# A change to a kernel

A Trainium2 kernel in raw Bass. Each change is traced through the code before it is run; then its result is given, and at the end why.

## The inputs

The reference program's inputs, by name, type and shape:

~~~text
L0_attn_x: float32 [8, 1024, 128]
L0_attn_Wq: float32 [128, 128]
L0_attn_bq: float32 [128]
L0_attn_Wk: float32 [128, 128]
L0_attn_bk: float32 [128]
L0_attn_Wv: float32 [128, 128]
L0_attn_bv: float32 [128]
L0_attn_Wo: float32 [128, 128]
L0_attn_bo: float32 [128]
L0_ffn_Wg: float32 [8, 128]
L0_ffn_W1: float32 [8, 512, 128]
L0_ffn_b1: float32 [8, 512]
L0_ffn_Wo: float32 [128, 256]
L0_ffn_bo: float32 [128]
L1_attn_Wq: float32 [128, 128]
L1_attn_bq: float32 [128]
L1_attn_Wk: float32 [128, 128]
L1_attn_bk: float32 [128]
L1_attn_Wv: float32 [128, 128]
L1_attn_bv: float32 [128]
L1_attn_Wo: float32 [128, 128]
L1_attn_norm_w: float32 [8]
L1_ffn_shared_w1: float32 [512, 128]
L1_ffn_shared_b1: float32 [512]
L1_ffn_shared_w2: float32 [128, 512]
L1_ffn_shared_b2: float32 [128]
L1_ffn_router_w: float32 [8, 128]
L1_ffn_router_b: float32 [8]
L1_ffn_spec_w1: float32 [8, 512, 128]
L1_ffn_spec_b1: float32 [8, 512]
L1_ffn_spec_w2: float32 [8, 128, 512]
L1_ffn_spec_b2: float32 [8, 128]
~~~

## The kernel

This version passes the check below. Parts that the changes do not touch are left out, as marked.

~~~python
import itertools
from contextlib import ExitStack
import concourse.bass as bass
from concourse import mybir
from concourse.alu_op_type import AluOpType as ALU
P = 128
D = 128
SEQS, SEQ = 8, 1024
TOKENS = SEQS * SEQ
T = SEQ // P
H, DH = 16, 8
E = 8
FF = 512
ROWS = 256
UNROLL = 4
REGION = TOKENS + ROWS
ROUTED = 2 * TOKENS // ROWS + E
# ... lines 18 to 21 left out
DUMMY = E * REGION
X1_SHARED = DUMMY + ROWS
XW = D + 2
YROWS = 2 * TOKENS
NDIFF = 5
C_IDENT, C_BLOCK, C_PREFIX, C_STATE = 0, 128, 256, 384
C_SHIFT = C_STATE + NDIFF * 32
C_HEAD = C_SHIFT + 4 * 128
# ... lines 30 to 34 left out
C_JOB = C_SIN + T * DH
C_TOKEN = C_JOB + ROUTED
C_PAD = C_TOKEN + TOKENS // P
JOBS = (ROUTED, ROUTED + SHARED)
NC_COLS = C_PAD + ROWS // P
R_QKV0, R_O0, R_QKV1, R_GATE = 0, 384, 512, 896
NR_COLS = R_GATE + E
EPS = 1e-5
def program(nc, x_in, consts, bias_row, w_attn0, w_attn1, w_gate, w_out0, w_exp0, w_exp1, b_out0, b_out1,
            norm_w, out, xs, ys):
    fp32, bf16, i32 = mybir.dt.float32, mybir.dt.bfloat16, mybir.dt.int32
    f32r = mybir.dt.float32r
    ACT, AX = mybir.ActivationFunctionType, mybir.AxisListType
    def flat(a):
        return a.rearrange("p a d -> p (a d)")
    def at(i, n):
        return slice(i, i + n) if isinstance(i, int) else bass.DynSlice(i, n)
    with ExitStack() as ctx:
        def sb(name, shape, dt=fp32):
            return ctx.enter_context(nc.sbuf_tensor(name, shape, dt))
        def sem(name):
            return ctx.enter_context(nc.semaphore(name))
        X = sb("X", [P, SEQS * T, D])
        K = sb("K", [P, NC_COLS])
        WA = [sb(f"WA{n}", [P, 4 * D]) for n in range(2)]
        WG = [sb(f"WG{n}", [P, E]) for n in range(2)]
# ... lines 61 to 63 left out
        ones16 = sb("ones16", [P, P], bf16)
        gains = sb("gains", [P, T * SEQS, 2])
        carry = [sb(f"carry{n}", [P, E]) for n in range(2)]
# ... lines 67 to 72 left out
        ident = K[:, C_IDENT:C_IDENT + P]
        block = K[:, C_BLOCK:C_BLOCK + P]
        xn = sb("xn", [P, T, D])
        xnT = sb("xnT", [P, T * P])
        qk = sb("qk", [P, T, 2 * D])
# ... lines 78 to 84 stand in the diff
        rs = sb("rs", [P, 3, 2 * T])
        mx = sb("mx", [P, 2, 2 * H])
        den = sb("den", [P, T, H])
# ... lines 88 to 94 stand in the diff
        stds = sb("stds", [P, 2, 2])
        bn1 = sb("bn1", [P, 2, 6])
        bn2 = sb("bn2", [P, 2, 6])
# ... lines 98 to 134 left out
        banks = [ctx.enter_context(nc.psum_tensor(f"bank{n}", [P, 512], fp32)) for n in range(8)]
# ... lines 136 to 144 left out
        def s(name):
            if name not in S:
                S[name] = sem(name)
# ... lines 148 to 155 stand in the diff
                     "a1_p a1_mask2 a1_sums a1_scopy a1_idx2 "
                     "a1_scat0 a1_scat1 a1_scat2 a1_scat3 a1_scat4 a1_scat5 a1_scat6 a1_scat7 "
# ... lines 158 to 160 left out
        for n in range(2):
            for name in "table pads".split():
                s(f"{name}{n}")
            for name in ("xt cols h sig act y ysb st", "xt cols h act y ysb st")[n].split():
                for u in range(2):
                    s(f"b{n}_{name}{u}")
            for m in range(UNROLL):
                for name in "x w spot".split():
                    s(f"b{n}_{name}{m}")
# ... lines 170 to 188 stand in the diff
            word, n = words[eng is not nc.vector], next(spots)
            eng.wait_ge(signal, value)
            eng.tensor_tensor(word[:, n:n + 1], word[:, 0:1], word[:, 0:1], ALU.add)
        LAST = (JOBS[0] // UNROLL - 1, JOBS[1] // UNROLL - 1)
        LEAD = (0, AHEAD // UNROLL)
        TAIL = JOBS[1] // UNROLL - BEHIND // UNROLL
        def every_group(eng, n, run):
# ... lines 196 to 200 left out
            else:
                run(1)
                with eng.Fori(2, TAIL) as i:
                    run(i)
                for i in range(TAIL, LAST[1] + 1):
                    run(i)
        def natural(n, i):
# ... lines 208 to 217 stand in the diff
            return (i, m + 1) if m + 1 < UNROLL else (i + 1, 0)
        def before(i, m):
            return (i, m - 1) if m > 0 else (i - 1, UNROLL - 1)
        def wait_earlier(eng, signal, value):
            if not isinstance(value, int) or value > 0:
                eng.wait_ge(signal, value)
# ... lines 224 to 237 left out
        def need(eng, signal, i, n, each=1, more=0):
            value = each * (T * i + n) + more
            wait_earlier(eng, signal, min(value, each * TOKENS // P) if isinstance(value, int) else value)
        def need_apart(eng, signal, i, n, each=1):
            value = each * (T * i + n)
            if not isinstance(value, int):
                wait_apart(eng, signal, value, settle=False)
            elif value > 0:
                eng.wait_ge(signal, value)
# ... lines 247 to 263 stand in the diff
            v.tensor_reduce(lr[:, 0, :], gates, AX.X, ALU.max)
            v.drain()
            v.tensor_tensor(tmp, gates, spread(lr[:, 0, :]), ALU.subtract).then_inc(dmax, 1)
            beside(0)
            v.wait_ge(p_ready, i + 1)
            v.tensor_reduce(lr[:, 1, :], prob, AX.X, ALU.add)
            v.scalar_tensor_tensor(tmp, prob, 1.0, rank, ALU.is_equal, ALU.mult)
            v.drain()
            v.tensor_reduce(lr[:, 3, :], tmp, AX.X, ALU.max)
# ... lines 273 to 279 stand in the diff
            beside(3)
            v.drain()
            v.tensor_reduce(lr[:, 2, :], pos, AX.X, ALU.max)
            beside(4)
# ... lines 284 to 301 left out
            v.tensor_tensor(mask16[:, :, :], hot1, hot2, ALU.add).then_inc(mask, 1)
            beside(9)
            v.drain()
            beside(10)
# ... lines 306 to 315 stand in the diff
            v.drain()
            v.tensor_reduce(lr[:, 4, :], hot1, AX.X, ALU.add)
# ... lines 318 to 327 stand in the diff
        def make_table(v, n):
            cnt, til, cum, gap = (lr[:, k, :] for k in range(4))
            whole = lr[:, 4, :].bitcast(i32)
            jobs = K[0:1, C_JOB:C_JOB + ROUTED]
# ... lines 332 to 359 left out
            v.tensor_tensor(table[n][:, :], jw[:, 2, :], jw[:, 0, :], ALU.add).then_inc(s(f"table{n}"), 1)
# ... lines 361 to 365 left out
        tiles = range(T)
        @block_.sync
        def _(sp):
            def load_x(b):
                sp.dma_start(X[:, T * b:T * (b + 1), :], x_in[b * SEQ:(b + 1) * SEQ, :]
                             .rearrange("(t p) d -> p t d", p=P)).then_inc(s("a0_x"), 16)
# ... lines 372 to 374 left out
            sp.dma_start(K[:, :], consts).then_inc(s("const_in"), 16)
            sp.dma_start(WA[0][:, :], w_attn0).then_inc(s("w_in"), 16)
            sp.dma_start(WA[1][:, :], w_attn1).then_inc(s("w_in"), 16)
            for n in range(2):
                sp.dma_start(WG[n][:, :], w_gate[n]).then_inc(s("w_in"), 16)
# ... lines 380 to 387 left out
            for b in range(1, SEQS):
                sp.wait_ge(s("a0_x"), 16 * b)
# ... lines 390 to 403 left out
            def load_rows(n, i, m, row):
# ... lines 405 to 408 left out
                own = slice(1, D + 1) if natural(n, i) else slice(0, XW)
# ... lines 410 to 433 left out
            def body(i):
                def step(r, stage):
                    def load_got(i, t):
                        need(sp, s("a1_ln1"), i, t - T + 1)
                        sp.dma_start(got[:, t, :, :].rearrange("p c d -> p (c d)"),
                                     ys[0][at(2 * (SEQ * i + P * t), 2 * P), :].rearrange("(p c) d -> p (c d)", c=2))\
                            .then_inc(s(f"got{t}"), 16)
                    def store(i, t):
                        need(sp, s("a1_ln2"), i, t + 1)
                        sp.dma_start(xs[1][at(X1_SHARED + SEQ * i + P * t, P), 1:D + 1], xn2[:, t, 1:D + 1])\
                            .then_inc(s(f"a1_nat{t % 4}"), 16)
                    stage(8, load_got)
                    stage(-3, store)
                stream(i, step)
            each_body(sp, body)
            sp.wait_ge(s("setup_done"), 1)
            for m in range(4):
                sp.wait_ge(s(f"a1_nat{m}"), 16 * SEQS * T // 4)
# ... lines 452 to 469 left out
            def store_pair(p):
                sp.wait_ge(s("c_sum"), p + 1)
                sp.dma_start(out[ROWS * p:ROWS * (p + 1), :].rearrange("(t p) d -> p t d", p=P),
                             X[:, 2 * p:2 * p + 2, :]).then_inc(s("c_store"), 16)
            brought = stored = 0
            for step in range(BEHIND):
# ... lines 476 to 479 left out
                else:
                    done = pairs_done(step - 4)
# ... lines 482 to 493 left out
        def _(g):
            g.memset(vpad[:, :, :, :].rearrange("p t g c -> p (t g c)"), 0.0)
            g.memset(words[1][:, :], 0.0)
            g.memset(pads[:, :, :], 0.0)
            g.drain()
# ... lines 499 to 510 stand in the diff
                        return
                    for m in range(UNROLL):
                        u = m % 2
                        wait_apart(g, s(f"b{n}_ysb{u}"), use(i, m) + 1, settle=(m == 0))
                        for a_ in range(ROWS // P):
                            g.indirect_dma_start(ys[n], bass.IndirectOffsetOnAxis(spot[m][:, a_:a_ + 1], 0),
# ... lines 517 to 525 stand in the diff
            def body(i):
                def step(r, stage):
                    def causal(i, t):
                        need_apart(g, s("a1_sqr"), i, t + 1)
                        all_scores = score[:, t % 2, :, :, :].rearrange("p a b c -> p (a b) c")
                        g.affine_select(out=all_scores, in_=all_scores, compare_op=ALU.is_ge, fill=0.0, base=0,
                                        pattern=[[0, H], [1, P]], channel_multiplier=-1)\
                            .then_inc(s("a1_mask"), 1)
                    def scatter_tile(i, t):
                        need_apart(g, s("a1_idx2"), i, t + 1)
                        g.tensor_copy(xn2[:, t, 0:1], K[:, at(C_TOKEN + T * i + t, 1)])
                        g.drain()
                        for c in range(2):
                            g.indirect_dma_start(xs[1], bass.IndirectOffsetOnAxis(idx[:, t, c:c + 1], 0),
                                                 xn2[:, t, 0:XW], None).then_inc(s(f"a1_scat{t}"), 16)
                    stage(0, causal)
                    stage(-8, scatter_tile)
                stream(i, step)
# ... lines 544 to 546 left out
        def _(a):
            def experts(n):
                def act_group(i):
                    for m in range(UNROLL):
                        k, u = use(i, m), m % 2
                        for half in range(2):
# ... lines 553 to 555 left out
                            a.wait_ge(s(f"b{n}_h{u}"), 2 * k + half + 1)
# ... lines 557 to 560 left out
                            for c in range(2):
                                cc = 2 * half + c
                                bias = WT[m][:, FF + cc:FF + cc + 1]
                                if n == 0:
                                    last_ = a.activation(SG[u][:, c, :], hp[:, c, :], ACT.Sigmoid, bias=bias)
                                else:
# ... lines 567 to 597 stand in the diff
                return a.activation(dst, src, ACT.Copy)
            def body(i):
                def step(r, stage):
                    def roots():
                        if not isinstance(i, int) or 0 <= T * i + r + 7 < TOKENS // P + 9:
# ... lines 603 to 646 left out
                    def copy_split(side):
                        def work(i, t):
                            need(a, s("a1_splitT_ps"), i, t, 2, side + 1)
                            for hh in range(4 if side == 0 else 0):
                                rows = slice(32 * hh, 32 * hh + 32)
# ... lines 652 to 683 left out
            a.activation(gains[:, :, 1], behind[:, :], ACT.Exp).then_inc(s("a1_p"), 1)
            experts(1)
        @block_.vector
        def _(v):
# ... lines 688 to 710 left out
            v.tensor_copy(prefix16[:, :], K[:, C_PREFIX:C_PREFIX + P]).then_inc(s("setup_done"), 1)
# ... lines 712 to 717 left out
            for c in range(2):
                v.tensor_tensor(rS[:, :, :, c], sin[:, :, :, c],
                                ws[:, :, 1 - c].unsqueeze(1).broadcast_to([P, T, 4]), ALU.mult)
            v.wait_ge(s("bias_rows"), 48)
# ... lines 722 to 791 stand in the diff
                    else:
# ... lines 793 to 811 stand in the diff
                    v.wait_ge(s(f"b{n}_y{u}"), k + 1)
                    sent = min(k - 2 * LEAD[n], JOBS[0] // 2) if isinstance(k, int) else k - 2 * LEAD[n]
# ... lines 814 to 818 left out
                    if natural(n, i):
                        pair = UNROLL * i + m if i < LEAD[n] else AHEAD + UNROLL * (i - TAIL) + m
                        rows = X[:, 2 * pair:2 * pair + 2, :]
                        v.drain()
                        v.tensor_tensor(rows, rows, YT[u][:, :, :], ALU.add)
                def aim(i, m):
# ... lines 825 to 827 left out
                    v.scalar_tensor_tensor(spot[m][:, :], XT[m][:, :, D + 1], WT[m][:, (FF + 4, 2 * FF + 4)[n]:(FF + 5, 2 * FF + 5)[n]],
                                           XT[m][:, :, 0], ALU.not_equal, ALU.add).then_inc(s(f"b{n}_spot{m}"), 1)
                def gate(i, m):
# ... lines 831 to 834 left out
                    for c in range(2):
                        last = v.scalar_tensor_tensor(HT[u][:, c, :], hp[:, c, :], WT[m][:, FF + c:FF + c + 1],
# ... lines 837 to 868 left out
            def scale_gains():
                v.wait_ge(s("a1_p"), 1)
                odds, first = gains[:, :, 1], gains[:, :, 0]
# ... lines 872 to 876 left out
            def add_routed(p):
                v.wait_ge(s(f"got{p % 8}"), 16 * (SEQS + p // 8 + 1))
                v.drain()
                for c in range(2):
                    for a_ in range(2):
                        t = 2 * p + a_
                        done = v.scalar_tensor_tensor(X[:, t, :], got_pair(p)[:, a_, c, :], gains[:, t, c:c + 1], X[:, t, :],
# ... lines 884 to 898 left out
            def body(i):
                def step(r, stage):
# ... lines 901 to 908 left out
                    def add_expert(c):
                        def work(i, t):
# ... lines 911 to 915 left out
                    def stats1(i, t):
                        v.bn_stats(bn1[:, t % 2, :], row(i, t))
# ... lines 918 to 941 left out
                    def turn(i, t):
# ... lines 943 to 971 left out
                    def low(i, t):
                        need(v, s("a1_high"), i, t + 1)
                        for side in range(2):
                            if side == 0:
                                dst, hi = split[:, 0, :, 1:4:2, :], split[:, 0, :, 0:3:2, :]
                            else:
                                dst, hi = split[:, 1, :, 2:4, :], split[:, 1, :, 0:2, :]
                            x = heads_of(qk[:, t, D * side:D * side + D]).unsqueeze(2).broadcast_to([P, H, 2, DH])
                            last = v.tensor_tensor(dst, x, hi, ALU.subtract)
# ... lines 981 to 989 left out
                    def add_attention(i, t):
                        need(v, s("a1_o"), i, t + 1)
                        v.tensor_tensor(row(i, t), row(i, t), banks[6][:, P:2 * P], ALU.add)\
                            .then_inc(s("a1_x1"), 1)
                    def stats2(i, t):
                        v.bn_stats(bn2[:, t % 2, :], row(i, t))
# ... lines 996 to 1040 left out
                def normalise2(i, t):
                    wait_earlier(v, s(f"a1_nat{t % 4}"), 16 * (2 * i + t // 4))
                    wait_earlier(v, s(f"a1_scat{t}"), 32 * i)
                    v.tensor_scalar(xn2[:, t, 1:D + 1], flat(X[:, at(T * i + t, 1), :]), moments[:, (t + 1) % 2, 1, 0:1],
                                    recs[:, 0, 1:2],
                                    ALU.subtract, ALU.mult).then_inc(s("a1_ln2"), 1)
# ... lines 1047 to 1070 left out
                def keep_rows(i, t):
                    wait_earlier(v, s(f"a1_scat{t}"), 32 * i)
                    v.tensor_copy(idx[:, t, :], rows1[:, :]).then_inc(s("a1_idx2"), 1)
                stream(i, step)
            each_body(v, body)
            make_table(v, 1)
# ... lines 1077 to 1094 stand in the diff
                for t in range(T - 1):
                    pe.matmul(pos[:, t + 1:T, :], ones16[:, :],
# ... lines 1097 to 1103 stand in the diff
                def flip(i, m):
                    k, u = use(i, m), m % 2
                    pe.wait_ge(s(f"b{n}_x{m}"), 16 * (i + 1))
# ... lines 1107 to 1133 left out
                def pe_group(i):
                    first, last = (isinstance(i, int) and i == at_ for at_ in (0, LAST[n]))
# ... lines 1136 to 1144 left out
                        down(i, UNROLL - 1)
                every_group(pe, n, pe_group)
            pe.wait_ge(s("const_in"), 16)
# ... lines 1148 to 1205 stand in the diff
                    def scores(i, t):
                        need(pe, s("a1_splitT"), i, t + 1, 2)
# ... lines 1208 to 1217 left out
                    def mix(i, t):
# ... lines 1219 to 1228 left out
                        for d in range(NDIFF if t > 0 else 0):
                            for g in range(4):
                                own = slice(32 * g, 32 * g + 32)
# ... lines 1232 to 1259 left out
                    def project(i, t):
# ... lines 1261 to 1265 left out
                    def flip_x1(i, t):
                        need(pe, s("a1_ln1"), i, t + 1)
                        need(pe, s("a1_sqr"), i, t - 4)
                        pe.transpose(banks[2][:, 0:P], xn[:, t, :], ident).then_inc(s("a1_t1"), 1)
# ... lines 1270 to 1317 left out
def constants():
# ... lines 1319 to 1331 left out
    def rows(a):
# ... lines 1333 to 1342 left out
def kernel(**inputs):
# ... lines 1344 to 1381 left out
    xs = [nc.dram_tensor(f"xs{n}", (DUMMY + ROWS + n * TOKENS, XW), fp32, kind="Internal").ap() for n in range(2)]
# ... lines 1383 to 1386 left out
~~~

## The check

Each version is built for the chip and then run in the instruction-level simulator with its race detector on. The run must end, and the outputs must be finite and agree with the reference within bounds. A version can fail by a data race, a semaphore race, a deadlock, NaN or inf, wrong values, a read of memory that it has not written, or a refusal by the build. The simulator fills memory that was never written with NaN and refuses most reads of bytes that still belong to an earlier tile. The race detector takes semaphore waits and drains, with what follows from them, as order. Queue order serves between TensorE's matmuls and transposes, except in the row-tile case below; on another engine it does not order a compute instruction's write after an earlier compute instruction's read, whatever the distance. It also counts as data races, when nothing orders them, two engines on one PSUM bank and 32-partition quadrant, reads included; two matmuls from different row tiles of one tiling mode into one bank and quadrant; and two Pool instructions in which different Q7 cores both read or both write the same 16 partitions, the cores being counted from each operand's start partition. A wait on an engine's compute instruction covers its earlier compute instructions. Most reads of SBUF or PSUM bytes last written under another tensor's name are refused, padding included.

## Change 1, to the kernel above

~~~diff
--- before.py
+++ after.py
@@ -78,7 +78,7 @@
         val = sb("val", [P, T, D + 1])
         qT = sb("qT", [P, T * P])
         y = sb("y", [P, T, D])
-        xn2 = sb("xn2", [P, T, XW + 1])
+        xn2 = sb("xn2", [P, 2 * T, XW + 1])
         kvm = sb("kvm", [P, D + H])
         stats = sb("stats", [P, 2 * T, 6])
         mv = sb("mv", [P, 2 * T, 2])
@@ -88,7 +88,7 @@
         lg = sb("lg", [P, 6, T, E])
         lr = sb("lr", [P, 8, T])
         mask16 = sb("mask16", [P, T, E], bf16)
-        idx = sb("idx", [P, T, 2], i32)
+        idx = sb("idx", [P, 2 * T, 2], i32)
         gcur = sb("gcur", [P, T, 2])
         got = sb("got", [P, T, 2, D])
         moments = sb("moments", [P, 2, 2, 2])
@@ -148,8 +148,8 @@
             return S[name]
         for name in ("const_in w_in bias_in bias_split bias_rows setup_done zeroed "
                      "a0_x a0_ln1 a0_t1 a0_xT a0_qkv a0_qsub a0_v a0_exp a0_t2 a0_qT a0_kv a0_kvm "
-                     "a0_num a0_y a0_t3 a0_yT a0_o a0_x1 a0_ln2 a0_t4 a0_x2T a0_gate a0_dmax "
-                     "a0_p a0_mask a0_pre a0_idx a0_scat "
+                     "a0_num a0_y a0_t3 a0_yT a0_o a0_ln2 a0_t4 a0_x2T a0_gate a0_dmax "
+                     "a0_p a0_mask a0_pre a0_idx a0_scat0 a0_scat1 "
                      "a1_mv a1_std a1_ln1 a1_t1 a1_xT a1_qkv a1_qv a1_hsum a1_hstd a1_rope a1_high a1_plain "
                      "a1_qT a1_ph a1_feat a1_split a1_splitT_ps a1_splitT a1_prod a1_qk a1_sqr a1_mask a1_z "
                      "a1_zT a1_st a1_state a1_o a1_x1 a1_var2 a1_ln2 a1_t4 a1_x2T a1_gate a1_gcopy "
@@ -170,19 +170,6 @@
         words = [sb(f"word{n}", [1, 128]) for n in range(2)]
         spots = itertools.count(1)
         block_ = ctx.enter_context(nc.Block())
-        def rsqrt(v, work):
-            r, a, t = work[:, 0], work[:, 1], work[:, 2]
-            v.tensor_scalar(r.bitcast(i32), a.bitcast(i32), 1, None, ALU.logical_shift_right)
-            v.drain()
-            v.tensor_scalar(r.bitcast(i32), r.bitcast(i32), -1.0, float(0x5F3759DF), ALU.mult, ALU.add)
-            for _ in range(3):
-                v.drain()
-                v.scalar_tensor_tensor(t, r, -0.5, r, ALU.mult, ALU.mult)
-                v.drain()
-                v.tensor_tensor(t, t, a, ALU.mult)
-                v.drain()
-                v.scalar_tensor_tensor(r, t, 1.5, r, ALU.add, ALU.mult)
-            v.drain()
         def wait_apart(eng, signal, value, settle=True):
             if settle:
                 eng.drain()
@@ -208,10 +195,6 @@
             return n == 1 and isinstance(i, int) and (0 <= i < LEAD[1] or i >= TAIL)
         def pairs_done(step):
             return 0 if step < 5 else min((step - 4) * PAIRS // (BEHIND - 5), AHEAD + step, PAIRS - 1)
-        def each_sequence(eng, run):
-            run(0)
-            with eng.Fori(1, SEQS) as i:
-                run(i)
         def use(i, m):
             return 2 * i + m // 2
         def after(i, m):
@@ -247,17 +230,15 @@
         def values_of(t):
             return vpad[:, t, :, :].rearrange("p g (h c) -> p g h c", c=40)[:, :, :, 0:DH]
         def scattered(n):
-            return [(s("a0_scat"), 32 * T)] if n == 0 else [(s(f"a1_scat{t}"), 32) for t in tiles]
-        def each_pair(eng, body):
-            body(-1, False, True)
-            body(0, True, True)
-            with eng.Fori(1, SEQS - 1) as i:
-                body(i, True, True)
-            body(SEQS - 1, True, False)
+            return [(s(f"a0_scat{u}"), 16 * T) for u in range(2)] if n == 0 else [(s(f"a1_scat{t}"), 32) for t in tiles]
+        def passes(body):
+            for i in range(-2, SEQS + 1):
+                body(i, i + 2 < SEQS, 0 <= i + 1 < SEQS, 0 <= i < SEQS, 0 <= i - 1 < SEQS)
         def spread(a):
             return a.unsqueeze(2).broadcast_to([P, T, E])
         rank = K[:, C_RANK:C_RANK + E].unsqueeze(1).broadcast_to([P, T, E])
         def routing(v, i, gates, beside):
+            turn = T * (i % 2)
             dmax, p_ready, mask, pre, idx_ready = (s(f"a0_{k}") for k in ("dmax", "p", "mask", "pre", "idx"))
             prob, hot1, hot2, pos, tmp = (lg[:, k] for k in range(5))
             v.wait_ge(s("a0_gate"), i + 1)
@@ -273,7 +254,7 @@
             beside(1)
             v.drain()
             v.tensor_tensor(hot1, rank, spread(lr[:, 3, :]), ALU.is_equal)
-            v.tensor_copy(xn2[:, :, D + 1], lr[:, 3, :])
+            v.tensor_copy(xn2[:, turn:turn + T, D + 1], lr[:, 3, :])
             beside(2)
             v.drain()
             v.scalar_tensor_tensor(pos, hot1, -2.0, prob, ALU.mult, ALU.add)
@@ -306,10 +287,10 @@
             v.drain()
             beside(11)
             v.wait_ge(pre, i + 1)
-            v.tensor_tensor(pos, banks[7][:, 256:256 + T * E].rearrange("p (t e) -> p t e", e=E),
+            v.tensor_tensor(pos, banks[6][:, 352:352 + T * E].rearrange("p (t e) -> p t e", e=E),
                             carry[0][:, :].unsqueeze(1).broadcast_to([P, T, E]), ALU.add)
             v.drain()
-            v.tensor_tensor(carry[0][:, :], carry[0][:, :], banks[7][:, 320:320 + E], ALU.add)
+            v.tensor_tensor(carry[0][:, :], carry[0][:, :], banks[6][:, 416:416 + E], ALU.add)
             v.tensor_tensor(hot1, hot1, pos, ALU.mult)
             v.tensor_tensor(hot2, hot2, pos, ALU.mult)
             beside(12)
@@ -318,10 +299,8 @@
             v.tensor_reduce(lr[:, 5, :], hot2, AX.X, ALU.add)
             beside(13)
             v.drain()
-            for signal, count in scattered(0):
-                wait_earlier(v, signal, count * i)
-            v.tensor_copy(idx[:, :, 0], lr[:, 4, :])
-            v.tensor_copy(idx[:, :, 1], lr[:, 5, :]).then_inc(idx_ready, 1)
+            v.tensor_copy(idx[:, turn:turn + T, 0], lr[:, 4, :])
+            v.tensor_copy(idx[:, turn:turn + T, 1], lr[:, 5, :]).then_inc(idx_ready, 1)
             beside(14)
             v.drain()
             beside(15)
@@ -499,12 +478,12 @@
             g.wait_ge(s("const_in"), 16)
             g.tensor_copy(pads[:, :, 0], K[:, C_PAD:C_PAD + ROWS // P]).then_inc(s("zeroed"), 1)
             g.drain()
-            def scatter(n, i, ready):
-                wait_apart(g, ready, i + 1)
-                for t in tiles:
+            def scatter(i):
+                g.wait_ge(s("a0_idx"), i + 1)
+                for t in range(T * (i % 2), T * (i % 2) + T):
                     for c in range(2):
-                        g.indirect_dma_start(xs[n], bass.IndirectOffsetOnAxis(idx[:, t, c:c + 1], 0),
-                                             xn2[:, t, 0:XW], None).then_inc(s(f"a{n}_scat"), 16)
+                        g.indirect_dma_start(xs[0], bass.IndirectOffsetOnAxis(idx[:, t, c:c + 1], 0),
+                                             xn2[:, t, 0:XW], None).then_inc(s(f"a0_scat{i % 2}"), 16)
             def send_all(n):
                 def send_group(i):
                     if natural(n, i):
@@ -517,9 +496,8 @@
                                                  YT[u][:, a_, :], None, bounds_check=2 * TOKENS - 1,
                                                  oob_is_err=False).then_inc(s(f"b{n}_st{u}"), 16)
                 every_group(g, n, send_group)
-            def sequence(i):
-                scatter(0, i, s("a0_idx"))
-            each_sequence(g, sequence)
+            for i in range(SEQS):
+                scatter(i)
             g.memset(queriesT[:, :, :, :].rearrange("p g h c -> p (g h c)").bitcast(fp32), 0.0)\
                 .then_inc(s("zeroed"), 1)
             send_all(0)
@@ -567,31 +545,31 @@
                                     last_ = a.activation(HT[u][:, cc, :], hp[:, c, :], ACT.Gelu_apprx_tanh, bias=bias)
                             last_.then_inc(s(f"b{n}_{'sig' if n == 0 else 'act'}{u}"), 1)
                 every_group(a, n, act_group)
-            def evac_pair(src, dst, wait, i, done, per=2):
-                for half in range(2):
-                    a.wait_ge(wait, per * i + half + 1)
-                    a.activation(dst[:, 512 * half:512 * (half + 1)], banks[src + half][:, :], ACT.Copy)\
-                        .then_inc(done, 1)
-            def body(i, back, front):
-                if back:
-                    evac_pair(0, qT, s("a0_t3"), i, s("a0_yT"))
-                    evac_pair(0, qT, s("a0_t4"), i, s("a0_x2T"))
-                if front:
-                    evac_pair(5, xnT, s("a0_t1"), i + 1, s("a0_xT"))
-                if back:
-                    a.wait_ge(s("a0_dmax"), i + 1)
+            def evac(half, dst, wait, i, done):
+                a.wait_ge(wait, 2 * i + half + 1)
+                a.activation(dst[:, 512 * half:512 * (half + 1)], banks[2 + half][:, :], ACT.Copy).then_inc(done, 1)
+            def body(i, norm, project, attend, route):
+                f = i + 1
+                if project:
+                    for half in range(2):
+                        evac(half, xnT, s("a0_t1"), f, s("a0_xT"))
+                if route:
+                    for half in range(2):
+                        evac(half, qT, s("a0_t4"), i - 1, s("a0_x2T"))
+                    a.wait_ge(s("a0_dmax"), i)
                     a.activation(lg[:, 0], lg[:, 4], ACT.Exp).then_inc(s("a0_p"), 1)
-                if front:
-                    f = i + 1
-                    for t in tiles:
+                for t in tiles:
+                    if project:
                         a.wait_ge(s("a0_qsub"), T * f + t + 1)
-                        a.activation(val[:, t, 0:D], banks[2 + t % 2][:, 2 * D:3 * D], ACT.Copy)\
+                        a.activation(val[:, t, 0:D], banks[t % 2][:, 2 * D:3 * D], ACT.Copy)\
                             .then_inc(s("a0_v"), 1)
-                        if t % 4 == 3:
-                            a.activation(qk[:, t - 3:t + 1, :], qk[:, t - 3:t + 1, :], ACT.Exp)\
-                                .then_inc(s("a0_exp"), 1)
-                    evac_pair(0, qT, s("a0_t2"), f, s("a0_qT"))
-            each_pair(a, body)
+                    if attend and t < 2:
+                        evac(t, qT, s("a0_t3"), i, s("a0_yT"))
+                    if project and t % 4 == 3:
+                        a.activation(qk[:, t - 3:t + 1, :], qk[:, t - 3:t + 1, :], ACT.Exp)\
+                            .then_inc(s("a0_exp"), 1)
+                        evac(t // 4, qT, s("a0_t2"), f, s("a0_qT"))
+            passes(body)
             experts(0)
             a.wait_ge(s("zeroed"), 2)
             def copy(dst, src):
@@ -722,70 +700,54 @@
             v.wait_ge(s("zeroed"), 1)
             v.drain()
             heads = "p (h d) -> p h d"
-            def body(i, back, front):
-                f = i + 1
-                if back:
-                    nums = [banks[b][:, :].rearrange("p (a c) -> p a c", a=2) for b in (5, 6, 2, 3)]
-                    for half in range(2):
-                        pairs = (2 * half, 2 * half + 1)
-                        for c in pairs:
-                            v.wait_ge(s("a0_num"), (T // 2) * i + c + 1)
-                            v.tensor_scalar(den[:, 2 * c:2 * c + 2, :], nums[c][:, :, D:D + H], 1e-6, None, ALU.add)
-                        v.drain()
-                        own = slice(4 * half, 4 * half + 4)
-                        v.reciprocal(den[:, own, :], den[:, own, :])
-                        v.drain()
-                        for c in pairs:
-                            v.tensor_tensor(y[:, 2 * c:2 * c + 2, :].rearrange("p a (h d) -> p a h d", d=DH),
-                                            nums[c][:, :, 0:D].rearrange("p a (h d) -> p a h d", d=DH),
-                                            den[:, 2 * c:2 * c + 2, :].unsqueeze(3).broadcast_to([P, 2, H, DH]),
-                                            ALU.mult).then_inc(s("a0_y"), 1)
-                if front:
-                    wait_apart(v, s("a0_x"), 16 * f + 16)
+            def body(i, norm, project, attend, route):
+                f, g2 = i + 1, i + 2
+                nums = [banks[4 + c][:, 0:2 * (D + H)].rearrange("p (a c) -> p a c", a=2) for c in range(4)]
+                def denominators(half):
+                    for c in (2 * half, 2 * half + 1):
+                        v.wait_ge(s("a0_num"), (T // 2) * i + c + 1)
+                        v.tensor_scalar(den[:, 2 * c:2 * c + 2, :], nums[c][:, :, D:D + H], 1e-6, None, ALU.add)
+                def invert(half):
+                    own = slice(4 * half, 4 * half + 4)
+                    v.reciprocal(den[:, own, :], den[:, own, :])
+                def quotients(half):
+                    for c in (2 * half, 2 * half + 1):
+                        v.tensor_tensor(y[:, 2 * c:2 * c + 2, :].rearrange("p a (h d) -> p a h d", d=DH),
+                                        nums[c][:, :, 0:D].rearrange("p a (h d) -> p a h d", d=DH),
+                                        den[:, 2 * c:2 * c + 2, :].unsqueeze(3).broadcast_to([P, 2, H, DH]),
+                                        ALU.mult).then_inc(s("a0_y"), 1)
+                def add_attention(half):
+                    v.wait_ge(s("a0_o"), 2 * i + half + 1)
+                    rows = X[:, T * i + 4 * half:T * i + 4 * half + 4, :]
+                    v.tensor_tensor(rows, rows, banks[4 + half][:, :].rearrange("p (a d) -> p a d", a=4), ALU.add)
+                def stats2(half):
+                    for t in range(4 * half, 4 * half + 4):
+                        v.bn_stats(stats[:, T + t, :], X[:, T * i + t, :])
+                def stats1():
+                    v.wait_ge(s("a0_x"), 16 * g2 + 16)
                     for t in tiles:
-                        v.bn_stats(stats[:, t, :], flat(X[:, at(T * f + t, 1), :]))
-                    v.drain()
-                    for t in tiles:
+                        v.bn_stats(stats[:, t, :], X[:, T * g2 + t, :])
+                def moments_of(first):
+                    for t in range(first, first + T):
                         v.bn_aggr(mv[:, t, :], stats[:, t, :])
-                if back:
-                    for half in range(2):
-                        v.wait_ge(s("a0_o"), 2 * i + half + 1)
-                        rows = X[:, at(T * i + 4 * half, 4), :]
-                        last = v.tensor_tensor(rows, rows,
-                                               banks[2 + half][:, :].rearrange("p (a d) -> p a d", a=4), ALU.add)
-                        if half == 1:
-                            last.then_inc(s("a0_x1"), 1)
-                        v.drain()
-                        for t in range(4 * half, 4 * half + 4):
-                            v.bn_stats(stats[:, T + t, :], flat(X[:, at(T * i + t, 1), :]))
-                    v.drain()
-                    for t in range(T, 2 * T):
-                        v.bn_aggr(mv[:, t, :], stats[:, t, :])
-                v.drain()
-                own = slice(0 if front else T, 2 * T if back else T)
-                v.tensor_scalar(rs[:, 1, own], mv[:, own, 1], EPS, None, ALU.add)
-                v.drain()
-                rsqrt(v, rs[:, :, own])
-                if back:
-                    if not isinstance(i, int) or i > 0:
-                        wait_apart(v, s("a0_scat"), 16 * 2 * T * i)
-                    v.tensor_copy(xn2[:, :, 0], K[:, at(C_TOKEN + T * i, T)])
-                    for t in tiles:
-                        last = v.tensor_scalar(xn2[:, t, 1:D + 1], flat(X[:, at(T * i + t, 1), :]), mv[:, T + t, 0:1],
-                                               rs[:, 0, T + t:T + t + 1], ALU.subtract, ALU.mult)
-                        if t % 4 == 3:
-                            last.then_inc(s("a0_ln2"), 1)
-                if front:
-                    for t in tiles:
-                        last = v.tensor_scalar(xn[:, t, :], flat(X[:, at(T * f + t, 1), :]), mv[:, t, 0:1],
-                                               rs[:, 0, t:t + 1], ALU.subtract, ALU.mult)
-                        if t % 4 == 3:
-                            last.then_inc(s("a0_ln1"), 1)
+                own = slice(0 if norm else T, 2 * T if attend else T)
+                def root(k):
+                    r, a_, t_ = rs[:, 0, own], rs[:, 1, own], rs[:, 2, own]
+                    if k == 0:
+                        v.tensor_scalar(a_, mv[:, own, 1], EPS, None, ALU.add)
+                    elif k == 1:
+                        v.tensor_scalar(r.bitcast(i32), a_.bitcast(i32), 1, None, ALU.logical_shift_right)
+                    elif k == 2:
+                        v.tensor_scalar(r.bitcast(i32), r.bitcast(i32), -1.0, float(0x5F3759DF), ALU.mult, ALU.add)
+                    elif k % 3 == 0:
+                        v.scalar_tensor_tensor(t_, r, -0.5, r, ALU.mult, ALU.mult)
+                    elif k % 3 == 1:
+                        v.tensor_tensor(t_, t_, a_, ALU.mult)
+                    else:
+                        v.scalar_tensor_tensor(r, t_, 1.5, r, ALU.add, ALU.mult)
                 def less_maximum(k):
                     t = k // 2
-                    if not front:
-                        return
-                    src = banks[2 + t % 2][:, 0:2 * D].rearrange(heads, d=DH)
+                    src = banks[t % 2][:, 0:2 * D].rearrange(heads, d=DH)
                     if k % 2 == 0:
                         v.wait_ge(s("a0_qkv"), T * f + t + 1)
                         v.tensor_reduce(mx[:, t % 2, :], src, AX.X, ALU.max)
@@ -793,19 +755,56 @@
                         v.tensor_tensor(qk[:, t, :].rearrange(heads, d=DH), src,
                                         mx[:, t % 2, :].unsqueeze(2).broadcast_to([P, 2 * H, DH]), ALU.subtract)\
                             .then_inc(s("a0_qsub"), 1)
-                if back:
-                    routing(v, i, banks[7][:, 0:T * E].rearrange("p (t e) -> p t e", e=E), less_maximum)
+                attention = {0: lambda: denominators(0), 1: lambda: invert(0), 2: lambda: (quotients(0), denominators(1)),
+                             3: lambda: invert(1), 4: lambda: quotients(1), 6: lambda: add_attention(0),
+                             7: lambda: stats2(0), 8: lambda: add_attention(1), 9: lambda: stats2(1),
+                             10: lambda: moments_of(T)}
+                def beside(k):
+                    if project:
+                        less_maximum(k)
+                    if attend and k in attention:
+                        attention[k]()
+                    if norm and k == 5:
+                        moments_of(0)
+                    if (norm or attend) and k >= 11:
+                        root(k - 11)
+                if attend:
+                    v.wait_ge(s("a0_kv"), i + 1)
+                    v.tensor_tensor(kvm[:, 0:D], banks[7][:, 288:288 + D], block, ALU.mult)
+                    v.tensor_scalar(kvm[:, D:D + H], K[:, C_HEAD:C_HEAD + H], banks[7][:, 288 + D:288 + D + 1], None,
+                                    ALU.mult).then_inc(s("a0_kvm"), 1)
+                if norm:
+                    stats1()
+                v.drain()
+                if route:
+                    routing(v, i - 1, banks[6][:, 288:288 + T * E].rearrange("p (t e) -> p t e", e=E), beside)
                 else:
                     for k in range(2 * T):
-                        less_maximum(k)
+                        beside(k)
                         v.drain()
-                if front:
-                    v.wait_ge(s("a0_kv"), f + 1)
-                    v.tensor_tensor(kvm[:, 0:D], banks[4][:, 0:D], block, ALU.mult)
-                    v.tensor_scalar(kvm[:, D:D + H], K[:, C_HEAD:C_HEAD + H], banks[4][:, D:D + 1], None, ALU.mult)\
-                        .then_inc(s("a0_kvm"), 1)
                 v.drain()
-            each_pair(v, body)
+                for k in range(5, 12):
+                    if norm or attend:
+                        root(k)
+                        v.drain()
+                if norm:
+                    for t in tiles:
+                        last = v.tensor_scalar(xn[:, t, :], X[:, T * g2 + t, :], mv[:, t, 0:1],
+                                               rs[:, 0, t:t + 1], ALU.subtract, ALU.mult)
+                        if t % 4 == 3:
+                            last.then_inc(s("a0_ln1"), 1)
+                if attend:
+                    turn = T * (i % 2)
+                    if i >= 2:
+                        v.wait_ge(s(f"a0_scat{i % 2}"), 32 * T * (i // 2))
+                    v.tensor_copy(xn2[:, turn:turn + T, 0], K[:, C_TOKEN + T * i:C_TOKEN + T * i + T])
+                    for t in tiles:
+                        last = v.tensor_scalar(xn2[:, turn + t, 1:D + 1], X[:, T * i + t, :], mv[:, T + t, 0:1],
+                                               rs[:, 0, T + t:T + t + 1], ALU.subtract, ALU.mult)
+                        if t % 4 == 3:
+                            last.then_inc(s("a0_ln2"), 1)
+                v.drain()
+            passes(body)
             def experts(n):
                 def finish(i, m):
                     k, u = use(i, m), m % 2
@@ -1077,18 +1076,16 @@
             experts(1)
         @block_.tensor
         def _(pe):
-            def transposes(src, bank0, i, per, ready, done, halves=range(2)):
-                for half in halves:
-                    pe.wait_ge(ready, per * i + per * (half + 1) // 2)
-                    for t in range(4):
-                        last = pe.transpose(banks[bank0 + half][:, P * t:P * (t + 1)], src(4 * half + t), ident)
-                    last.then_inc(done, 1)
+            def transposes(src, half, done):
+                for t in range(4):
+                    last = pe.transpose(banks[2 + half][:, P * t:P * (t + 1)], src(4 * half + t), ident)
+                last.then_inc(done, 1)
             def biased(dst, lhsT, rhs, col, n):
                 pe.matmul(dst, ones3[:, :], brow[:, col:col + n], start=True, stop=False)
                 return pe.matmul(dst, lhsT, rhs, start=False, stop=True)
             def routing_sums(i):
                 pe.wait_ge(s("a0_mask"), i + 1)
-                pos = banks[7][:, 256:256 + T * E].rearrange("p (t e) -> p t e", e=E)
+                pos = banks[6][:, 352:352 + T * E].rearrange("p (t e) -> p t e", e=E)
                 for t in tiles:
                     pe.matmul(pos[:, t, :], prefix16[:, :], mask16[:, t, :], start=(t == 0), stop=False,
                               skip_group_check=True)
@@ -1097,7 +1094,7 @@
                               mask16[:, t, :].unsqueeze(1).broadcast_to([P, T - 1 - t, E]),
                               start=False, stop=(t == T - 2), skip_group_check=True)
                 for t in tiles:
-                    last = pe.matmul(banks[7][:, 320:320 + E], ones16[:, :], mask16[:, t, :],
+                    last = pe.matmul(banks[6][:, 416:416 + E], ones16[:, :], mask16[:, t, :],
                                      start=(t == 0), stop=(t == T - 1), skip_group_check=True)
                 last.then_inc(s("a0_pre"), 1)
             def experts(n):
@@ -1148,58 +1145,94 @@
             pe.wait_ge(s("w_in"), 16 * 7)
             pe.wait_ge(s("bias_rows"), 48)
             pe.wait_ge(s("setup_done"), 1)
-            def body(i, back, front):
+            def body(i, norm, project, attend, route):
                 f = i + 1
-                if back:
-                    pe.wait_ge(s("a0_kvm"), i + 1)
-                    for c, b in enumerate((5, 6, 2, 3)):
-                        if c % 2 == 0:
-                            pe.wait_ge(s("a0_qT"), 2 * i + c // 2 + 1)
-                        for t in range(2):
-                            last = pe.matmul(banks[b][:, 256 * t:256 * t + D + H],
-                                             qT[:, P * (2 * c + t):P * (2 * c + t + 1)], kvm[:, :],
-                                             start=True, stop=True)
-                        last.then_inc(s("a0_num"), 1)
-                    transposes(lambda t: y[:, t, :], 0, i, T // 2, s("a0_y"), s("a0_t3"))
-                    for half in range(2):
-                        pe.wait_ge(s("a0_yT"), 2 * i + half + 1)
-                        for t in range(4):
-                            k = 4 * half + t
-                            last = biased(banks[2 + half][:, D * t:D * (t + 1)], qT[:, P * k:P * (k + 1)],
-                                          WA[0][:, 3 * D:4 * D], R_O0, D)
-                        last.then_inc(s("a0_o"), 1)
-                    transposes(lambda t: xn2[:, t, 1:D + 1], 0, i, 2, s("a0_ln2"), s("a0_t4"))
-                if front:
-                    transposes(lambda t: xn[:, t, :], 5, f, 2, s("a0_ln1"), s("a0_t1"))
-                if back:
-                    for t in tiles:
-                        if t % 4 == 0:
-                            pe.wait_ge(s("a0_x2T"), 2 * i + t // 4 + 1)
-                        last = pe.matmul(banks[7][:, E * t:E * (t + 1)], qT[:, P * t:P * (t + 1)], WG[0][:, :],
-                                         start=True, stop=True)
-                    last.then_inc(s("a0_gate"), 1)
-                if not front:
-                    routing_sums(i)
-                    return
-                pe.wait_ge(s("a0_xT"), 2 * f + 2)
-                for t in tiles:
+                def project_tile(t):
+                    if not project:
+                        return
+                    if t == 0:
+                        pe.wait_ge(s("a0_xT"), 2 * f + 1)
+                    elif t == 4:
+                        pe.wait_ge(s("a0_xT"), 2 * f + 2)
                     if t >= 2:
                         pe.wait_ge(s("a0_qsub"), T * f + t - 1)
                         pe.wait_ge(s("a0_v"), T * f + t - 1)
-                    biased(banks[2 + t % 2][:, 0:3 * D], xnT[:, P * t:P * (t + 1)], WA[0][:, 0:3 * D],
+                    biased(banks[t % 2][:, 0:3 * D], xnT[:, P * t:P * (t + 1)], WA[0][:, 0:3 * D],
                            R_QKV0, 3 * D).then_inc(s("a0_qkv"), 1)
-                    if back and t == 5:
-                        routing_sums(i)
-                for half in range(2):
+                def flip_y(half):
+                    if attend:
+                        pe.wait_ge(s("a0_y"), (T // 2) * i + 2 * half + 2)
+                        transposes(lambda t: y[:, t, :], half, s("a0_t3"))
+                def output(half):
+                    if not attend:
+                        return
+                    pe.wait_ge(s("a0_yT"), 2 * i + half + 1)
+                    for t in range(4):
+                        k = 4 * half + t
+                        last = biased(banks[4 + half][:, D * t:D * (t + 1)], qT[:, P * k:P * (k + 1)],
+                                      WA[0][:, 3 * D:4 * D], R_O0, D)
+                    last.then_inc(s("a0_o"), 1)
+                def keys_values(half):
+                    if not project:
+                        return
                     pe.wait_ge(s("a0_exp"), 2 * f + half + 1)
                     pe.wait_ge(s("a0_v"), T * f + 4 * half + 4)
                     for t in range(4 * half, 4 * half + 4):
-                        last = pe.matmul(banks[4][:, 0:D + 1], qk[:, t, D:2 * D], val[:, t, :],
-                                         start=(t == 0), stop=(t == T - 1))
+                        last = pe.matmul(banks[7][:, 288:288 + D + 1], qk[:, t, D:2 * D], val[:, t, :],
+                                         start=(t == 0), stop=(t == T - 1), skip_group_check=True)
                     if half == 1:
                         last.then_inc(s("a0_kv"), 1)
-                    transposes(lambda t: qk[:, t, 0:D], 0, f, 2, s("a0_exp"), s("a0_t2"), [half])
-            each_pair(pe, body)
+                    if attend:
+                        pe.wait_ge(s("a0_yT"), 2 * i + half + 1)
+                    else:
+                        pe.wait_ge(s("a0_xT"), 2 * f + half + 1)
+                    transposes(lambda t: qk[:, t, 0:D], half, s("a0_t2"))
+                if project:
+                    for half in range(2):
+                        pe.wait_ge(s("a0_ln1"), 2 * f + half + 1)
+                        if f > 0:
+                            pe.wait_ge(s("a0_qT"), 2 * i + half + 1)
+                        transposes(lambda t: xn[:, t, :], half, s("a0_t1"))
+                if attend:
+                    pe.wait_ge(s("a0_kvm"), i + 1)
+                    pe.wait_ge(s("a0_qT"), 2 * i + 2)
+                    for c in range(4):
+                        for t in range(2):
+                            last = pe.matmul(banks[4 + c][:, (D + H) * t:(D + H) * (t + 1)],
+                                             qT[:, P * (2 * c + t):P * (2 * c + t + 1)], kvm[:, :],
+                                             start=True, stop=True, skip_group_check=True)
+                        last.then_inc(s("a0_num"), 1)
+                if route:
+                    turn = T * ((i - 1) % 2)
+                    for half in range(2):
+                        pe.wait_ge(s("a0_ln2"), 2 * (i - 1) + half + 1)
+                        if project:
+                            pe.wait_ge(s("a0_xT"), 2 * f + half + 1)
+                        elif attend:
+                            pe.wait_ge(s("a0_qT"), 2 * i + half + 1)
+                        transposes(lambda t: xn2[:, turn + t, 1:D + 1], half, s("a0_t4"))
+                    for t in tiles:
+                        if t % 4 == 0:
+                            pe.wait_ge(s("a0_x2T"), 2 * (i - 1) + t // 4 + 1)
+                        last = pe.matmul(banks[6][:, 288 + E * t:288 + E * (t + 1)], qT[:, P * t:P * (t + 1)],
+                                         WG[0][:, :], start=True, stop=True, skip_group_check=True)
+                    last.then_inc(s("a0_gate"), 1)
+                project_tile(0)
+                project_tile(1)
+                flip_y(0)
+                project_tile(2)
+                flip_y(1)
+                output(0)
+                project_tile(3)
+                output(1)
+                project_tile(4)
+                if route:
+                    routing_sums(i - 1)
+                keys_values(0)
+                for t in range(5, T):
+                    project_tile(t)
+                keys_values(1)
+            passes(body)
             experts(0)
             def body(i):
                 def step(r, stage):
~~~

### Trace

1. The diff in order.
   - `xn2` and `idx` grow from T to 2T slots.
   - `a0_x1` goes. `a0_scat` becomes `a0_scat0`/`a0_scat1`.
   - `rsqrt`, `each_sequence` and `each_pair` go; `passes` runs i = -2..8 unrolled. `scattered(0)` has two entries.
   - `routing` indexes `turn = T * (i % 2)`, takes its sums from bank 6 columns 352 and 416, and loses its scatter wait.
   - The Pool scatter uses a plain wait.
   - ACT: `evac` works from banks 2 and 3.
   - Vector: numerators in banks 4 to 7, kv in bank 7 at 288, attention work moved into `beside`.
   - PE: qkv in banks 0/1, transposes in 2/3, numerators in 4..7, output in 4/5, gate at bank 6 column 288.

2. Column layout. `nums` takes 0:288 as two groups of 144, and D+H = 144. kv occupies 288:417 of bank 7. Bank 6 holds gates 288:352, `pos` 352:416, sums 416:424. All lie below 512 and do not overlap.

3. Do `has_written` clears break a sum? The Trainium skill's PSUM page says a first matmul clears bits over the bank and quadrants, not data. kv accumulates over t = 0..7; between its halves PE writes only banks 2/3 and 0/1, so bank 7 is not cleared. Numerators and gates are single matmuls. `pos` starts at t = 0 only, and the sums group starts after `pos` is complete. No partial sum is lost.

4. Bank 7: can `keys_values(0)` write while Vector reads numerator 3? PE first runs `output(1)`, which waits `a0_yT` 2i+2, which follows `flip_y(1)`, which waits `a0_y` 4i+4, the last quotient. Next pass, numerators wait `a0_kvm`, issued after Vector read kv. Closed.

5. Bank 6: gates are written after the numerators on PE. In a routing pass Vector waits `a0_gate` before any `beside`, so it reads no numerator meanwhile. `routing_sums` waits `a0_mask`, after the gate reads, and comes after `output(1)`, so after `quotients(1)`. Vector's `pos` read follows `a0_pre`; the next writes wait `a0_kvm`, or for i = 8 `a0_ln2` 15 and 16, both later on Vector. Closed.

6. Banks 4/5: `output(0)` follows the first two quotients through `a0_y` 4i+2, and these read banks 4 and 5. `add_attention` waits `a0_o`; the next numerators wait the next `a0_kvm`.

7. Banks 2/3 rotate through t1, t4, t3, t2. t1 waits `a0_qT` 2i+half+1. t4 waits `a0_xT`, or at i = 7 `a0_qT` 15 and 16; at i = 8 PE has already met `a0_yT` 16. t3 follows the `a0_x2T` waits. Pass 0 has no route: `flip_y(1)` writes bank 3 before the printed wait `a0_xT` 2f+2 at tile 4. Is ACT's xT read of bank 3 unordered? `project_tile(2)` precedes it and waits `a0_v` T*f+1, which ACT raises after both xT copies. A wait covers ACT's earlier instructions, so it is ordered. t2 waits `a0_yT`, or at i = -1 `a0_xT`.

8. Banks 0/1: tiles 2..7 wait `a0_qsub` and `a0_v` two tiles back. Tiles 0 and 1 follow `a0_xT`, which ACT raises after the earlier pass's eight value copies, each behind `a0_qsub`. ACT and Vector do not read one tile together.

9. Deadlock, middle pass i = 3 (f = 4). Vector `beside(0)` needs tile 0 and numerators, both ahead on PE. `beside(2)` yields y half 0, then `flip_y(0)` and tile 2, needed at `beside(4)`. Quotients 1 at 4 release `flip_y(1)`; ACT copies yT halves at t = 0 and 1, needing subtractions at 1 and 3. Output 0 and tile 3 meet `beside(6)`; output 1 and tile 4 meet `beside(8)`. Mask is raised before `beside(9)`, releasing `routing_sums`. `keys_values(0)` needs exp of tiles 0..3, subtracted by `beside(7)`. Tile 5 then serves `beside(10)`. ACT waits at t = 3 for t2, which needs nothing later from ACT. i = -2 uses only Vector, i = -1 has no attention, i = 7 no projection, i = 8 only routing; each guard matches its increments.

10. qT is rewritten three times per pass: each ACT copy waits a transpose that PE issued after the previous consumer of qT (numerators, gates, outputs). The wait covers these reads.

11. Vector hazards. Denominators at 0, invert at 1, quotients at 2 have the printed drains; 2 to 3 and 3 to 4 too. Additions at 6 and 8 feed stats at 7 and 9; the drains there are in lines 284 to 301, left out, but `less_maximum` in the passing version needs its `mx` result across the same even-to-odd steps. 9, 10 and 11 are separated by printed drains, as are 12 to 15, so `root(0)` to `root(4)` are ordered. Roots 5..11 each drain. Roots 3..11 make three Newton rounds, as the removed loop did.

12. Slot reuse. Sequence i uses slot half i%2. Before i = 2 Vector waits `a0_scat0` 256: 16 DMAs of 16, all from sequence 0, since sequence 2's DMAs need a later `a0_idx`. i = 7 waits `a0_scat1` 768. No other increment can meet these waits. The same wait covers `idx` and column D+1, written one pass later. Columns 0, 1..128 and 129 are all written before a scatter reads 0:130. Final counts are 4*256 = 1024 each, equal to 16T*SEQS.

13. The Pool wait lost `wait_apart`. All values are now Python integers, and the printed `need_apart` likewise uses a bare wait for integers. The semaphore still orders idx and rows, because it covers Vector's earlier writes.

14. X loads: Vector waits 16*g2+16, serial on SP. `xn` is rewritten after `a0_qkv` waits, hence after t1 read it. kvm and y are guarded by PE signals. Operands keep legal engines, with one PSUM tensor per Vector instruction. SBUF grows by 4,256 bytes per partition; the total cannot be formed. Other users of `a0_x1` or the removed helpers, if any, would be in left-out lines.

15. The riskiest new access is bank 3 in pass 0, closed by the `a0_v` wait in `project_tile(2)`; next is the bank 6 and 7 sharing, closed by `a0_y`, `a0_mask` and `a0_kvm`. No fault was found, so the forecast is a pass, with some doubt for the unseen lines.

Verdict before the run: it passes the check (chance of passing: 82 in 100).

### Result

The version passed the check. It also gave the right result on a Trainium2 chip.

## Why change 1 passed

A near version failed with a data race:

~~~text
RaceCondition: Single-core race (core 0)
READ(rs) without proper synchronization with prior op WRITE(rs) which is DVE instruction #292, but this READ is only synchronized with DVE instructions through #290.
Prior Instruction I-4653 : DVE TensorTensor out=[dt.float32@rs_set+32:[[48, 128], [1, 16]]] in=[dt.float32@rs_set+32:[[48, 128], [1, 16]], dt.float32@rs_set+16:[[48, 128], [1, 16]]] op=AluOpType.mult 
[cut]
~~~

From that version to this one:

~~~diff
--- before.py
+++ after.py
@@ -783,4 +783,5 @@
                         beside(k)
                         v.drain()
+                v.drain()
                 for k in range(5, 12):
                     if norm or attend:
~~~

The easiest place to break is the seam between `routing` and the remaining root steps. In a pass with `route` and with `norm` or `attend`, `beside(15)` runs `root(4)`, which is `v.tensor_tensor(t_, t_, a_, ALU.mult)`, and `routing`'s last printed step is `beside(15)`, with no drain after it. The loop `for k in range(5, 12):` then begins with `root(5)`, `v.scalar_tensor_tensor(r, t_, 1.5, r, ALU.add, ALU.mult)`, which reads `t_`. The added `v.drain()` ahead of that loop orders the two. The else branch already drains after every `beside(k)`, so only routed passes depend on it.

The near version lacks exactly that line. Its message names a DVE TensorTensor mult with output `rs_set+32` and inputs `rs_set+32` and `rs_set+16`. With rows of 16 in `rs`, these are `t_` and `a_` at full width, so the pass has both `norm` and `attend`. The reader is likely `root(5)` and the pass likely i = 1, the first with all three flags; the message does not print the reader.

The rule comes from the check's description: waits and drains count as order. The message says the read was synchronized only through #290 while the write is #292. The Trainium skill's VectorE page agrees that a same-engine read after write with nothing between can be stale.

The trace in hindsight. Step 11 came closest to the deciding place: it orders `root(0)` to `root(4)` and says "Roots 5..11 each drain". Those drains follow each root, so they do not cover `root(4)` to `root(5)` after `routing`; the trace did not name that seam or its `v.drain()`. Step 15 instead ranks bank 3 in pass 0 as riskiest, a place that holds by the `a0_v` wait. The forecast thus rests on sound bank, slot and deadlock traces plus one unexamined boundary. Step 11 also rested on left-out lines for the steps at 6 to 9, and step 14 on left-out lines for the space total and the removed names; the pass settles these for this version.

To carry over. When a chain of dependent Vector steps is spread over callbacks inside another routine and finished in a later loop, check the order at the hand-over itself, here `beside(15)` to `root(5)`, on each branch, as well as the drains inside each part.
